# A change to a kernel

A Trainium2 kernel in Tile for eight cores. Each change is traced through the code before it is run; then its result is given, and at the end why.

## The inputs

From the reference program:

~~~python
kernel_name = 'mk_adaln_d2_jaxref_r8_11a483'
~~~

The reference program's inputs, by name, type and shape, before any split over the cores:

~~~text
L0_attn_inputs: bfloat16 [8, 1024, 128]
L0_attn_Wq: bfloat16 [128, 32]
L0_attn_Wk: bfloat16 [128, 32]
L0_attn_Wvdown: bfloat16 [128, 32]
L0_attn_Wvup: bfloat16 [32, 128]
L0_ffn_Wg: bfloat16 [128, 128]
L0_ffn_bg: bfloat16 [128]
L0_ffn_We: bfloat16 [8, 128, 128]
L0_ffn_be: bfloat16 [8, 128]
L0_c: bfloat16 [8, 128]
L0_wmod: bfloat16 [128, 768]
L1_attn_Wq: bfloat16 [128, 128]
L1_attn_Wk: bfloat16 [128, 128]
L1_attn_Wv: bfloat16 [128, 128]
L1_attn_Wout: bfloat16 [128, 128]
L1_attn_bout: bfloat16 [128]
L1_ffn_W1: bfloat16 [8, 512, 128]
L1_ffn_b1: bfloat16 [8, 512]
L1_ffn_W2: bfloat16 [8, 128, 512]
L1_ffn_b2: bfloat16 [8, 128]
L1_c: bfloat16 [8, 128]
L1_wmod: bfloat16 [128, 768]
~~~

## The kernel

This version passes the check below.

~~~python
import heapq
import numpy as np
import concourse.bass as bass
import concourse.tile as tile
from concourse import mybir
F32 = mybir.dt.float32
BF = mybir.dt.bfloat16
F16 = mybir.dt.float16
U32 = mybir.dt.uint32
ALU = mybir.AluOpType
ACTF = mybir.ActivationFunctionType
AX = mybir.AxisListType
ALL8 = ("core_a", "core_b", "hbm")
NEG = -1e30
EPS = 1e-5
def input_shard_spec():
    return {
        "L0_attn_inputs": (ALL8, None, None),
        "L0_c": (ALL8, None),
        "L1_c": (ALL8, None),
        "L1_ffn_W1": (ALL8, None, None),
        "L1_ffn_b1": (ALL8, None),
        "L1_ffn_W2": (ALL8, None, None),
        "L1_ffn_b2": (ALL8, None),
    }
def _constants():
    ident = np.eye(128, dtype=np.float32)
    cmask = np.where(np.arange(128)[None, :] > np.arange(128)[:, None], NEG, 0.0).astype(np.float32)
    iota8 = np.tile(np.arange(8, dtype=np.float32), (128, 1))
    hm = (np.arange(128)[:, None] // 8 == np.arange(16)[None, :]).astype(np.float32)
    return np.concatenate([ident, cmask, iota8, hm], 1).astype(np.float32)
def kernel(tc, ins, outs):
    nc = tc.nc
    out = outs[0]
    V, S, P, T = nc.vector, nc.scalar, nc.gpsimd, nc.tensor
    consts_np = _constants()
    NC = consts_np.shape[1]
    ctab = nc.inline_tensor(consts_np)
    with (
        tc.sbuf_pool(name="w", bufs=1) as w,
        tc.sbuf_pool(name="big", bufs=1) as big,
        tc.sbuf_pool(name="wk", bufs=4) as wk,
        tc.sbuf_pool(name="pp", bufs=4) as pp,
        tc.psum_pool(name="ps", bufs=1) as ps,
    ):
        mode = {"start": True, "n": 0}
        def mt(dt=F32):
            cols = 512 if dt == F32 else 1024
            if mode["start"]:
                mode["n"] += 1
                if mode["n"] % 7 not in (3, 6):
                    return ps.tile([128, cols], dt, name="mx", tag="mx", bufs=5, offset=4096)
            return ps.tile([128, cols], dt, name="m", tag="m", bufs=2, offset=0)
        S.preload_act_table_set("natural_log_exp_and_others")
        wz = w.tile([128, 512], BF, name="wz")
        V.memset(wz[:], 0.0)
        fz = ps.tile([128, 512], F32, name="fz", tag="fz", bufs=1, offset=14336)
        def warm(n):
            for _ in range(n):
                T.matmul(fz[:], lhsT=wz[:, 0:128], rhs=wz[:], start=True, stop=True)
        regions = [tc.manual_schedule(engines={mybir.EngineType.PE})]
        regions[0].__enter__()
        warm(11)
        x = big.tile([128, 8, 128], BF, name="x")
        cst = w.tile([128, NC], F32, name="cst")
        csil = w.tile([128, 2], BF, name="csil")
        wm = [w.tile([128, 768], BF, name=f"wm{i}") for i in range(2)]
        xin = ins["L0_attn_inputs"][0].rearrange("(c p) d -> p c d", p=128)
        nc.sync.dma_start(out=x[:, 0:4, :], in_=xin[:, 0:4, :])
        nc.scalar.dma_start(out=wm[0][:], in_=ins["L0_wmod"][:])
        nc.sync.dma_start(out=csil[:, 0:1], in_=ins["L0_c"][:].rearrange("a p -> p a"))
        nc.scalar.dma_start(out=cst[:], in_=ctab[:])
        nc.sync.dma_start(out=x[:, 4:8, :], in_=xin[:, 4:8, :])
        nc.sync.dma_start(out=csil[:, 1:2], in_=ins["L1_c"][:].rearrange("a p -> p a"))
        wq0 = w.tile([128, 96], BF, name="wq0")
        nc.gpsimd.dma_start(out=wq0[:, 0:32], in_=ins["L0_attn_Wq"][:])
        nc.gpsimd.dma_start(out=wq0[:, 32:64], in_=ins["L0_attn_Wk"][:])
        nc.gpsimd.dma_start(out=wq0[:, 64:96], in_=ins["L0_attn_Wvdown"][:])
        wvup = w.tile([32, 128], BF, name="wvup")
        nc.gpsimd.dma_start(out=wvup[:], in_=ins["L0_attn_Wvup"][:])
        wgb = w.tile([128, 128], BF, name="wgb")
        nc.sync.dma_start(out=wgb[:], in_=ins["L0_ffn_Wg"][:])
        we = w.tile([128, 8, 128], BF, name="we")
        nc.sync.dma_start(out=we[:], in_=ins["L0_ffn_We"][:].rearrange("e d f -> d e f"))
        bgp = w.tile([128, 128], BF, name="bgp")
        bep = w.tile([128, 128], BF, name="bep")
        P.memset(bgp[:], 0.0)
        P.memset(bep[:], 0.0)
        nc.gpsimd.dma_start(out=bgp[0:1, :], in_=ins["L0_ffn_bg"][:].rearrange("(a b) -> a b", a=1))
        nc.gpsimd.dma_start(out=bep[0:8, :], in_=ins["L0_ffn_be"][:])
        wl1 = w.tile([128, 4, 128], BF, name="wl1")
        for n, k in enumerate(("Wq", "Wk", "Wv", "Wout")):
            nc.sync.dma_start(out=wl1[:, n, :], in_=ins["L1_attn_" + k][:])
        nc.sync.dma_start(out=wm[1][:], in_=ins["L1_wmod"][:])
        bout = w.tile([128, 128], BF, name="bout")
        nc.sync.dma_start(out=bout[:], in_=ins["L1_attn_bout"][:].rearrange("(a b) -> a b", a=1).to_broadcast([128, 128]))
        b2b = w.tile([128, 128], BF, name="b2b")
        nc.sync.dma_start(out=b2b[:], in_=ins["L1_ffn_b2"][:].to_broadcast([128, 128]))
        w1 = w.tile([128, 4, 128], BF, name="w1")
        nc.sync.dma_start(out=w1[:], in_=ins["L1_ffn_W1"][0].rearrange("(n p) h -> p n h", p=128))
        w2 = w.tile([128, 512], BF, name="w2")
        nc.sync.dma_start(out=w2[:], in_=ins["L1_ffn_W2"][0])
        b1 = w.tile([128, 4], BF, name="b1")
        nc.sync.dma_start(out=b1[:], in_=ins["L1_ffn_b1"][:].rearrange("a (n p) -> p (a n)", p=128))
        identf = cst[:, 0:128]
        cmf = cst[:, 128:256]
        iota8 = cst[:, 256:264]
        hmf = cst[:, 264:280]
        identb = w.tile([128, 128], BF, name="identb")
        V.tensor_copy(identb[:], identf)
        identh = w.tile([128, 128], F16, name="identh")
        S.copy(identh[:], identf)
        cmb = w.tile([128, 128], BF, name="cmb")
        S.copy(cmb[:], cmf)
        onesb = w.tile([128, 128], BF, name="onesb")
        V.memset(onesb[:], 1.0)
        e0 = w.tile([128, 128], BF, name="e0")
        V.memset(e0[:], 0.0)
        V.memset(e0[0:1, :], 1.0)
        epst = w.tile([128, 1], F32, name="epst")
        V.memset(epst[:], EPS)
        mhalf = w.tile([128, 1], F32, name="mhalf")
        V.memset(mhalf[:], -0.5)
        m8p = w.tile([128, 4, 128], BF, name="m8p")
        def ln_stats(src, n, tag, act):
            mv = wk.tile([128, n, 2], F32, name="mv" + tag)
            for c in range(n):
                st = wk.tile([128, 6], F32, name="st" + tag)
                V.bn_stats(st[:], src(c))
                V.bn_aggr(mv[:, c, :], st[:])
            rs = wk.tile([128, n], F32, name="rs" + tag)
            if act:
                S.activation(rs[:], mv[:, :, 1], ACTF.Ln, bias=epst[:])
                S.activation(rs[:], rs[:], ACTF.Exp, scale=-0.5)
            else:
                P.tensor_scalar(rs[:], mv[:, :, 1], EPS, 1.0, op0=ALU.add, op1=ALU.mult)
                P.tensor_tensor(rs[:], rs[:], mhalf[:, 0:1].to_broadcast([128, n]), op=ALU.pow)
            return mv, rs
        sil = w.tile([128, 2], F32, name="sil")
        sils = w.tile([128, 2, 2], BF, name="sils")
        colm, gate = [], []
        def silu(l):
            sl = slice(l, l + 1)
            S.activation(sil[:, sl], csil[:, sl], ACTF.Exp, scale=-1.0)
            V.tensor_scalar(sil[:, sl], sil[:, sl], 1.0, None, op0=ALU.add)
            V.reciprocal(sil[:, sl], sil[:, sl])
            V.tensor_tensor(sil[:, sl], sil[:, sl], csil[:, sl], op=ALU.mult)
            V.tensor_copy(sils[:, l, 0:1], sil[:, sl])
            V.tensor_tensor(sils[:, l, 1:2], sil[:, sl], sils[:, l, 0:1], op=ALU.subtract)
        def modulation(l):
            pm = mt()
            for n, k in enumerate((0, 1, 3, 4)):
                for j in range(2):
                    T.matmul(pm[:, n:n + 1], lhsT=wm[l][:, 128 * k:128 * k + 128], rhs=sils[:, l, j:j + 1], start=j == 0, stop=j == 1)
            cm = w.tile([128, 4], F32, name=f"colm{l}")
            V.tensor_copy(cm[:, 0:4:2], pm[:, 0:4:2])
            V.tensor_scalar(cm[:, 1:4:2], pm[:, 1:4:2], 1.0, None, op0=ALU.add)
            colm.append(cm)
            silb = w.tile([128, 2, 128], BF, name=f"silb{l}")
            V.tensor_copy(silb[:], sils[:, l, :].rearrange("p (a b) -> p a b", b=1).to_broadcast([128, 2, 128]))
            pg = mt()
            for n, k in enumerate((2, 5)):
                for j in range(2):
                    T.matmul(pg[:, 128 * n:128 * n + 128], lhsT=silb[:, j, :], rhs=wm[l][:, 128 * k:128 * k + 128], start=j == 0, stop=j == 1)
            g = w.tile([128, 256], F32, name=f"gate{l}")
            sg = wk.tile([128, 256], F32, name="sg")
            if l == 0:
                V.tensor_scalar(sg[:], pg[:, 0:256], 0.0, 2.0, op0=ALU.is_ge, op1=ALU.mult)
                V.tensor_scalar(sg[:], sg[:], -1.0, None, op0=ALU.add)
                V.tensor_tensor(g[:], pg[:, 0:256], sg[:], op=ALU.mult)
                V.scalar_tensor_tensor(g[:], g[:], 0.25, sg[:], op0=ALU.max, op1=ALU.mult)
            else:
                gs = wk.tile([128, 256], F32, name="gs", bufs=1)
                S.copy(gs[:], pg[:, 0:256])
                P.tensor_scalar(sg[:], gs[:], 0.0, 2.0, op0=ALU.is_ge, op1=ALU.mult)
                P.tensor_scalar(sg[:], sg[:], -1.0, 1.0, op0=ALU.add, op1=ALU.mult)
                P.tensor_tensor(g[:], gs[:], sg[:], op=ALU.mult)
                P.tensor_scalar(g[:], g[:], 0.25, 1.0, op0=ALU.max, op1=ALU.mult)
                P.tensor_tensor(g[:], g[:], sg[:], op=ALU.mult)
            gate.append(g)
        silu(0)
        modulation(0)
        wq3 = w.tile([128, 96], BF, name="wq3")
        wk3 = w.tile([128, 96], BF, name="wk3")
        P.tensor_copy(wq3[:].rearrange("p (r d) -> p r d", r=3), wq0[:, 0:32].rearrange("p (r d) -> p r d", r=1).to_broadcast([128, 3, 32]))
        P.tensor_copy(wk3[:].rearrange("p (r d) -> p r d", r=3), wq0[:, 32:64].rearrange("p (r d) -> p r d", r=1).to_broadcast([128, 3, 32]))
        pw0 = mt(BF)
        T.transpose(pw0[0:32, 0:128], wq0[:, 64:96], identb[:])
        wvdT = w.tile([32, 128], BF, name="wvdT")
        V.tensor_copy(wvdT[:], pw0[0:32, 0:128])
        pwc = mt()
        T.matmul(pwc[:, 0:128], lhsT=wvdT[:], rhs=wvup[:], start=True, stop=True)
        wc = w.tile([128, 128], F32, name="wc")
        V.tensor_tensor(wc[:], pwc[:, 0:128], gate[0][:, 0:128], op=ALU.mult)
        hT = big.tile([128, 1024], F32, name="hT")
        Qst = big.tile([96, 1024], BF, name="Qst")
        Kst = big.tile([96, 1024], BF, name="Kst")
        Vh = big.tile([128, 8, 128], BF, name="Vh")
        Vl = big.tile([128, 8, 128], BF, name="Vl")
        hh = big.tile([128, 1024], BF, name="hh")
        hl = big.tile([128, 1024], BF, name="hl")
        def norm_t(half):
            sl = slice(512 * half, 512 * half + 512)
            mv, rs = ln_stats(lambda c: x[:, 4 * half + c, :], 4, "a", True)
            pt = mt()
            if half:
                nmr = wk.tile([128, 4], F32, name="nmr")
                V.scalar_tensor_tensor(nmr[:], mv[:, :, 0], -1.0, rs[:], op0=ALU.mult, op1=ALU.mult)
            for cc in range(4):
                c = half * 4 + cc
                xn = wk.tile([128, 128], F32, name="xn")
                if half == 0:
                    V.tensor_scalar(xn[:], x[:, c, :], mv[:, cc, 0:1], rs[:, cc:cc + 1], op0=ALU.subtract, op1=ALU.mult)
                else:
                    S.activation(xn[:], x[:, c, :], ACTF.Identity, scale=rs[:, cc:cc + 1], bias=nmr[:, cc:cc + 1])
                T.transpose(pt[:, 128 * cc:128 * cc + 128], xn[:], identf)
            S.activation(hh[:, sl], pt[:], ACTF.Identity, scale=colm[0][:, 1:2], bias=colm[0][:, 0:1])
            V.tensor_scalar(hT[:, sl], pt[:], colm[0][:, 1:2], colm[0][:, 0:1], op0=ALU.mult, op1=ALU.add)
            (P if half else V).tensor_tensor(hl[:, sl], hT[:, sl], hh[:, sl], op=ALU.subtract)
        Qf = big.tile([32, 512], F32, name="Qf")
        Kf = big.tile([96, 512], F32, name="Kf")
        def proj_qk(half):
            sl = slice(512 * half, 512 * half + 512)
            nq = 96 if half else 32
            pk = mt()
            pq = mt()
            T.matmul(pk[0:96, :], lhsT=wk3[:], rhs=hh[:, sl], start=True, stop=False)
            T.matmul(pq[0:nq, :], lhsT=wq3[:, 0:nq], rhs=hh[:, sl], start=True, stop=False)
            T.matmul(pk[0:96, :], lhsT=wk3[:], rhs=hl[:, sl], start=False, stop=True)
            T.matmul(pq[0:nq, :], lhsT=wq3[:, 0:nq], rhs=hl[:, sl], start=False, stop=True)
            if half:
                S.copy(Kst[:, sl], pk[0:96, :])
                V.tensor_tensor(Kst[64:96, sl], pk[64:96, :], Kst[64:96, sl], op=ALU.subtract)
                S.copy(Qst[:, sl], pq[0:96, :])
                V.tensor_tensor(Qst[32:64, sl], pq[32:64, :], Qst[32:64, sl], op=ALU.subtract)
            else:
                S.copy(Kf[:], pk[0:96, :])
                V.tensor_copy(Qf[:], pq[0:32, :])
        def split_k():
            P.tensor_copy(Kst[:, 0:512], Kf[:])
            P.tensor_tensor(Kst[64:96, 0:512], Kf[64:96, :], Kst[64:96, 0:512], op=ALU.subtract)
        def proj_v(half):
            pv = mt()
            for cc in range(4):
                T.matmul(pv[:, 128 * cc:128 * cc + 128], lhsT=hT[:, 512 * half + 128 * cc:512 * half + 128 * cc + 128], rhs=wc[:], start=True, stop=True)
            vhs = Vh[:, 4 * half:4 * half + 4, :].rearrange("p a b -> p (a b)")
            S.copy(vhs, pv[:])
            V.tensor_tensor(Vl[:, 4 * half:4 * half + 4, :].rearrange("p a b -> p (a b)"), pv[:], vhs, op=ALU.subtract)
        vrb = w.tile([128, 7, 128], F32, name="vrb")
        def v_sums():
            pr = mt()
            for b in range(1, 8):
                T.matmul(pr[:, 0:128], lhsT=onesb[:], rhs=Vh[:, b, :], start=b == 1, stop=b == 7)
            V.tensor_copy(vrb[:, 0, :], pr[:, 0:128])
            cs = w.tile([128, 7, 128], F32, name="cs")
            for a, b in ((1, 4), (4, 7)):
                pr = mt()
                T.matmul(pr[:, 0:128 * (b - a)], lhsT=onesb[:], rhs=Vh[:, a:b, :].rearrange("p a b -> p (a b)"), start=True, stop=True)
                S.copy(cs[:, a:b, :].rearrange("p a b -> p (a b)"), pr[:, 0:128 * (b - a)])
            for i in range(1, 7):
                P.tensor_tensor(vrb[:, i, :], vrb[:, i - 1, :], cs[:, i, :], op=ALU.subtract)
        wgf = w.tile([128, 128], F32, name="wgf")
        P.tensor_copy(wgf[:], wgb[:])
        hm = w.tile([128, 16, 128], BF, name="hm")
        wT = w.tile([128, 4, 128], BF, name="wT")
        boutg = w.tile([128, 128], F32, name="boutg")
        def l1_weights():
            silu(1)
            modulation(1)
            P.tensor_copy(hm[:], hmf.rearrange("p (a b) -> p a b", b=1).to_broadcast([128, 16, 128]))
            pw = mt(BF)
            for n in range(4):
                T.transpose(pw[:, 128 * n:128 * n + 128], wl1[:, n, :], identb[:])
            V.tensor_copy(wT[:, 0:3, :], pw[:, 0:384].rearrange("p (a b) -> p a b", a=3))
            V.tensor_tensor(wT[:, 3, :], pw[:, 384:512], gate[1][:, 0:128], op=ALU.mult)
            P.tensor_tensor(boutg[:], bout[:], gate[1][:, 0:128], op=ALU.mult)
        def ffn_weights(fw):
            pw2 = mt(BF)
            for n in range(4):
                T.transpose(pw2[:, 128 * n:128 * n + 128], w2[:, 128 * n:128 * n + 128], identb[:])
            w2T = w.tile([128, 512], BF, name="w2T")
            V.tensor_copy(w2T[:], pw2[:, 0:512])
            pf = mt()
            for n in range(4):
                T.matmul(pf[:, 0:128], lhsT=w1[:, n, :], rhs=w2T[:, 128 * n:128 * n + 128], start=n == 0, stop=n == 3)
            wf = w.tile([128, 128], BF, name="wf")
            V.tensor_tensor(wf[:], pf[:, 0:128], gate[1][:, 128:256], op=ALU.mult)
            b1b = w.tile([128, 4, 128], BF, name="b1b")
            P.tensor_copy(b1b[:], b1[:].rearrange("p (a b) -> p a b", b=1).to_broadcast([128, 4, 128]))
            pb = mt()
            for n in range(4):
                T.matmul(pb[:, 0:128], lhsT=b1b[:, n, :], rhs=w2T[:, 128 * n:128 * n + 128], start=n == 0, stop=n == 3)
            bff = w.tile([128, 128], F32, name="bff")
            V.tensor_tensor(bff[:], pb[:, 0:128], b2b[:], op=ALU.add)
            P.tensor_tensor(bff[:], bff[:], gate[1][:, 128:256], op=ALU.mult)
            fw[0], fw[1] = wf, bff
        SC = float(32 ** -0.5)
        x2 = big.tile([128, 8, 128], F32, name="x2")
        x2b = big.tile([128, 8, 128], F32, name="x2b")
        QT = big.tile([128, 16, 1024], BF, name="QT")
        KT = big.tile([128, 1024], BF, name="KT")
        V1 = big.tile([128, 8, 16, 9], BF, name="V1")
        def l0_chunk(i, early):
            def evac(o_, i_):
                if early:
                    S.copy(o_, i_)
                else:
                    V.tensor_copy(o_, i_)
            def evac_mod(o_, i_, sc, bi):
                if early:
                    S.activation(o_, i_, ACTF.Identity, scale=sc, bias=bi)
                else:
                    V.tensor_scalar(o_, i_, sc, bi, op0=ALU.mult, op1=ALU.add)
            qs = slice(128 * i, 128 * i + 128)
            W = 128 * (i + 1)
            S2 = wk.tile([128, 1024], F32, name="S2", bufs=3)
            m = wk.tile([128, 2], F32, name="mx")
            npc = (W + 511) // 512
            for pc in range(npc):
                w0, w1_ = 512 * pc, min(W, 512 * pc + 512)
                n = w1_ - w0
                pS = mt()
                last = pc == npc - 1
                if i < 4:
                    T.matmul(pS[:, 0:n], lhsT=Qf[:, qs], rhs=Kf[0:32, 0:n], start=True, stop=False)
                else:
                    T.matmul(pS[:, 0:n], lhsT=Qst[:, qs], rhs=Kst[:, w0:w1_], start=True, stop=not last)
                if last:
                    T.matmul(pS[:, n - 128:n], lhsT=identb[:], rhs=cmb[:], start=False, stop=True)
                tz = wk.tile([128, 512], BF, name="tz")
                V.tensor_scalar(tz[:, 0:n], pS[:, 0:n], 0.0, NEG, op0=ALU.is_equal, op1=ALU.mult)
                V.tensor_tensor_reduce(S2[:, w0:w1_], in0=pS[:, 0:n], in1=tz[:, 0:n], scale=1.0,
                                       scalar=(-3e38 if pc == 0 else m[:, 0:1]), op0=ALU.add, op1=ALU.max,
                                       accum_out=m[:, pc:pc + 1])
            mx = m[:, npc - 1:npc]
            nm = wk.tile([128, 1], F32, name="nm")
            V.tensor_scalar(nm[:], mx, -SC, 0.0, op0=ALU.mult, op1=ALU.add)
            yield
            l = wk.tile([128, 1], F32, name="l")
            Pr = wk.tile([128, 1024], F16, name="Pr", bufs=3)
            S.activation(Pr[:, 0:W], S2[:, 0:W], ACTF.Exp, scale=SC, bias=nm[:], accum_out=l[:])
            f = wk.tile([128, 1], F32, name="f")
            P.tensor_scalar(f[:], mx, -1e29, 1.0, op0=ALU.is_lt, op1=ALU.mult)
            if i < 7:
                l2 = wk.tile([128, 1], F32, name="l2")
                P.tensor_scalar(l2[:], f[:], float(1024 - W), l[:], op0=ALU.mult, op1=ALU.add)
                l = l2
            yield
            pt = mt(F16)
            for b in range(i + 1):
                T.transpose(pt[:, 128 * b:128 * b + 128], Pr[:, 128 * b:128 * b + 128], identh[:])
            PT = wk.tile([128, 1024], F16, name="PT", bufs=3)
            evac(PT[:, 0:W], pt[:, 0:W])
            yield
            pa = mt()
            for b in range(i + 1):
                T.matmul(pa[:, 0:128], lhsT=PT[:, 128 * b:128 * b + 128], rhs=Vh[:, b, :], start=b == 0, stop=False)
                T.matmul(pa[:, 0:128], lhsT=PT[:, 128 * b:128 * b + 128], rhs=Vl[:, b, :], start=False, stop=b == i)
            rl = wk.tile([128, 1], F32, name="rl")
            V.reciprocal(rl[:], l[:])
            x1 = wk.tile([128, 128], F32, name="x1")
            if i < 7:
                A = wk.tile([128, 128], F32, name="A")
                V.scalar_tensor_tensor(A[:], vrb[:, i, :], f[:], pa[:, 0:128], op0=ALU.mult, op1=ALU.add)
                V.scalar_tensor_tensor(x1[:], A[:], rl[:], x[:, i, :], op0=ALU.mult, op1=ALU.add)
            else:
                V.scalar_tensor_tensor(x1[:], pa[:, 0:128], rl[:], x[:, i, :], op0=ALU.mult, op1=ALU.add)
            mv, rs = ln_stats(lambda c: x1[:], 1, "b", early)
            xn = wk.tile([128, 128], F32, name="xn2")
            V.tensor_scalar(xn[:], x1[:], mv[:, 0, 0:1], rs[:], op0=ALU.subtract, op1=ALU.mult)
            yield
            pt = mt()
            T.transpose(pt[:, 0:128], xn[:], identf)
            h2 = wk.tile([128, 128], F32, name="h2")
            evac_mod(h2[:], pt[:, 0:128], colm[0][:, 3:4], colm[0][:, 2:3])
            h2b = wk.tile([128, 128], BF, name="h2b")
            P.tensor_copy(h2b[:], h2[:])
            yield
            pl = mt()
            T.matmul(pl[:, 0:128], lhsT=h2[:], rhs=wgf[:], start=True, stop=False)
            T.matmul(pl[:, 0:128], lhsT=e0[:], rhs=bgp[:], start=False, stop=True)
            mx8 = wk.tile([128, 8], F32, name="mx8")
            V.max(mx8[:], pl[:, 0:128])
            ix8 = wk.tile([128, 8], U32, name="ix8")
            V.max_index(ix8[:], mx8[:], pl[:, 0:128])
            ng = wk.tile([128, 1], F32, name="ng")
            V.tensor_scalar(ng[:], mx8[:, 0:1], -1.0, 0.0, op0=ALU.mult, op1=ALU.add)
            yield
            je = wk.tile([128, 128], F32, name="je")
            pz = wk.tile([128, 1], F32, name="pz")
            S.activation(je[:], pl[:, 0:128], ACTF.Exp, bias=ng[:], accum_out=pz[:])
            pr_ = wk.tile([128, 1], F32, name="pr_")
            V.reciprocal(pr_[:], pz[:])
            V.tensor_single_scalar(ix8[:, 0:1], ix8[:, 0:1], 7, op=ALU.bitwise_and)
            ixf = wk.tile([128, 1], F32, name="ixf")
            V.tensor_copy(ixf[:], ix8[:, 0:1])
            m8 = wk.tile([128, 8], F32, name="m8")
            V.tensor_scalar(m8[:], iota8, ixf[:], pr_[:], op0=ALU.is_equal, op1=ALU.mult)
            mp = m8p[:, i % 4, :]
            P.tensor_copy(mp[:, 0:8], m8[:])
            yield
            pmt = mt(BF)
            T.transpose(pmt[:, 0:128], mp, identb[:])
            m8T = wk.tile([128, 128], BF, name="m8T")
            evac(m8T[:], pmt[:, 0:128])
            gm = wk.tile([128, 8, 128], BF, name="gm")
            for hf in range(2):
                pg = mt()
                T.matmul(pg[:], lhsT=h2b[:], rhs=we[:, 4 * hf:4 * hf + 4, :].rearrange("p a b -> p (a b)"), start=True, stop=True)
                if early and hf:
                    for e in range(4, 8):
                        S.activation(gm[:, e, :], pg[:, 128 * e - 512:128 * e - 384], ACTF.Copy, scale=m8[:, e:e + 1])
                    continue
                V.tensor_tensor(gm[:, 4 * hf:4 * hf + 4, :], pg[:].rearrange("p (a b) -> p a b", a=4),
                                m8[:, 4 * hf:4 * hf + 4].rearrange("p (a b) -> p a b", b=1).to_broadcast([128, 4, 128]),
                                op=ALU.mult)
            yield
            py = mt()
            for e in range(8):
                T.matmul(py[:, 0:128], lhsT=identb[:], rhs=gm[:, e, :], start=e == 0, stop=False)
            T.matmul(py[:, 0:128], lhsT=m8T[:], rhs=bep[:], start=False, stop=True)
            yg = wk.tile([128, 128], F32, name="yg")
            V.scalar_tensor_tensor(yg[:], py[:, 0:128], 0.0, gate[0][:, 128:256], op0=ALU.max, op1=ALU.mult)
            V.tensor_tensor(x2[:, i, :], yg[:], x1[:], op=ALU.add)
            P.tensor_tensor(x2b[:, i, :], x2[:, i, :], boutg[:], op=ALU.add)
            mv, rs = ln_stats(lambda c: x2[:, i, :], 1, "c", early)
            xb = wk.tile([128, 128], BF, name="xb")
            V.tensor_scalar(xb[:], x2[:, i, :], mv[:, 0, 0:1], rs[:], op0=ALU.subtract, op1=ALU.mult)
            yield
            ptb = mt(BF)
            T.transpose(ptb[:, 0:128], xb[:], identb[:])
            hb = wk.tile([128, 128], BF, name="hb")
            evac_mod(hb[:], ptb[:, 0:128], colm[1][:, 1:2], colm[1][:, 0:1])
            yield
            pqk = mt()
            T.matmul(pqk[:, 0:128], lhsT=wT[:, 0, :], rhs=hb[:], start=True, stop=True)
            T.matmul(pqk[:, 128:256], lhsT=wT[:, 1, :], rhs=hb[:], start=True, stop=True)
            T.matmul(pqk[:, 256:384], lhsT=hb[:], rhs=wT[:, 2, :], start=True, stop=True)
            qb = wk.tile([128, 128], BF, name="qb")
            evac(qb[:], pqk[:, 0:128])
            evac(KT[:, qs], pqk[:, 128:256])
            evac(V1[:, i, :, 0:8], pqk[:, 256:384].rearrange("p (h d) -> p h d", h=16))
            for eng, h0 in ((V, 0), (P, 10)):
                h1 = 10 if h0 == 0 else 16
                eng.tensor_tensor(QT[:, h0:h1, qs], qb[:].rearrange("p (a b) -> p a b", a=1).to_broadcast([128, h1 - h0, 128]), hm[:, h0:h1, :], op=ALU.mult)
        SC1 = float(8 ** -0.5)
        mine = big.tile([128, 8, 128], BF, name="mine")
        def exps(pS):
            Pt = pp.tile([128, 1024], BF, name="Pt")
            S.activation(Pt[:], pS[:], ACTF.Exp, scale=SC1)
            return Pt
        def tail(i, acc, co, last):
            a3 = acc[:, co:co + 144].rearrange("p (h d) -> p h d", h=16)
            r16 = wk.tile([128, 16], F32, name="r16")
            V.reciprocal(r16[:], a3[:, :, 8])
            an = wk.tile([128, 16, 8], BF, name="an")
            V.tensor_tensor(an[:], a3[:, :, 0:8], r16[:].rearrange("p (a b) -> p a b", b=1).to_broadcast([128, 16, 8]), op=ALU.mult)
            yield
            pt = mt(BF)
            T.transpose(pt[:, 0:128], an[:].rearrange("p a b -> p (a b)"), identb[:])
            aT = wk.tile([128, 128], BF, name="aT")
            V.tensor_copy(aT[:], pt[:, 0:128])
            yield
            py = mt()
            T.matmul(py[:, 0:128], lhsT=aT[:], rhs=wT[:, 3, :], start=True, stop=True)
            x3 = wk.tile([128, 128], F32, name="x3")
            V.tensor_tensor(x3[:], py[:, 0:128], x2b[:, i, :], op=ALU.add)
            mv, rs = ln_stats(lambda c: x3[:], 1, "d", last)
            x3b = wk.tile([128, 128], F32, name="x3b")
            P.tensor_tensor(x3b[:], x3[:], fw[1][:], op=ALU.add)
            xb = wk.tile([128, 128], BF, name="xb2")
            V.tensor_scalar(xb[:], x3[:], mv[:, 0, 0:1], rs[:], op0=ALU.subtract, op1=ALU.mult)
            yield
            ptb = mt(BF)
            T.transpose(ptb[:, 0:128], xb[:], identb[:])
            hb = wk.tile([128, 128], BF, name="hb2")
            V.tensor_scalar(hb[:], ptb[:, 0:128], colm[1][:, 3:4], colm[1][:, 2:3], op0=ALU.mult, op1=ALU.add)
            yield
            pz_ = mt()
            T.matmul(pz_[:, 0:128], lhsT=hb[:], rhs=fw[0][:], start=True, stop=True)
            V.tensor_tensor(mine[:, i, :], pz_[:, 0:128], x3b[:], op=ALU.add)
            if i in (2, 5):
                gather(i - 2, i + 1)
            elif i > 5:
                gather(i, i + 1)
        def gather(c0, c1):
            n = c1 - c0
            ev = big.tile([128, 8, n * 128], BF, name=f"every{c0}")
            mh = mine[:, c0:c1, :].rearrange("p a b -> p (a b)")
            with tc.collective(replica_groups=[list(range(8))], shared_outs=[ev[:]], sems=1) as cc:
                (recv,) = cc.sems
                inc = cc.remote_dma_broadcast_einops(ev[:], mh, remote_sem=recv, repeat="R p f -> S p R f")
                cc.wait_inc(recv, inc, acquire=[ev[:]])
            for c in range(n):
                nc.sync.dma_start(out=out[:, 128 * (c0 + c):128 * (c0 + c) + 128, :].rearrange("r p d -> p r d"),
                                  in_=ev[:, :, 128 * c:128 * c + 128])
        accs = {}
        pend = []
        done = {}
        def pv(t):
            qc, kc, h0, Pt = t
            acc, co, first = accs[qc]
            for jj in range(8):
                h = h0 + jj
                st = accs["fresh"].pop(id(acc), False)
                T.matmul(acc[:, co + 9 * h:co + 9 * h + 9], lhsT=Pt[:, 128 * jj:128 * jj + 128], rhs=V1[:, kc, h, :],
                         start=st, stop=done[qc] == 15 and jj == 7, skip_group_check=True)
            done[qc] += 1
            if done[qc] == 16:
                finish_chunk(qc)
        accs["fresh"] = {}
        def finish_chunk(qc):
            g = tail(qc, accs[qc][0], accs[qc][1], qc == 7)
            for dt in TAIL:
                at(clock["t"] + dt, lambda: next(g, None))
        def open_acc(qcs):
            acc = ps.tile([128, 512], F32, name="acc", tag="acc", bufs=2, offset=12288)
            accs["fresh"][id(acc)] = True
            for n, qc in enumerate(qcs):
                accs[qc] = (acc, 144 * n, n == 0)
                done[qc] = 0
        def unit(u):
            qc, kc, h0 = u
            pS = ps.tile([128, 1024], F32, name="pS", tag="S", bufs=2, offset=4096)
            for jj in range(2):
                T.matmul(pS[:, 512 * jj:512 * jj + 512], lhsT=KT[:, 128 * kc:128 * kc + 128],
                         rhs=QT[:, h0 + 4 * jj:h0 + 4 * jj + 4, 128 * qc:128 * qc + 128], start=True, stop=True)
            Pt = exps(pS)
            pend.append((qc, kc, h0, Pt))
            if len(pend) > 2:
                pv(pend.pop(0))
        heap = []
        clock = {"t": 0.0, "seq": 0}
        TAIL = (0.0, 1.2, 2.4, 5.0, 6.2)
        EARLY = (0.0, 1.2, 1.8, 2.5, 5.7, 6.4, 7.3, 8.0, 9.8, 12.0, 12.6)
        LATE = (0.0, 3.8, 5.6, 7.0, 10.6, 11.8, 14.0, 15.8, 18.0, 21.0, 22.2)
        T0 = 24.5
        START = (9.8, 11.3, 14.0, 20.0, 32.0, 46.0, 59.0, 71.0)
        UNIT = 0.95
        def at(t, fn):
            clock["seq"] += 1
            heapq.heappush(heap, (t, clock["seq"], fn))
        def run():
            while heap:
                t, _, fn = heapq.heappop(heap)
                clock["t"] = t
                fn()
        pairs = []
        for t in range(6):
            pairs += [(q, t) for q in range(t)] + [(t, k) for k in range(t + 1)]
        pairs += [(q, k) for q in range(6) for k in (6, 7)]
        pairs += [(q, k) for q in (6, 7) for k in range(8)]
        units = [(q, k, h0) for q, k in pairs for h0 in (0, 8)]
        def issue(u):
            if u[0] not in accs:
                open_acc({0: (0, 1, 2), 3: (3, 4, 5)}.get(u[0], (u[0],)))
            unit(u)
            if u == units[-1]:
                while pend:
                    pv(pend.pop(0))
        fw = {}
        norm_t(0)
        warm(4)
        at(7.2, lambda: proj_qk(0))
        at(8.3, lambda: norm_t(1))
        at(8.6, lambda: proj_v(0))
        at(10.8, lambda: proj_v(1))
        at(10.9, lambda: P.memset(m8p[:], 0.0))
        at(12.0, v_sums)
        at(13.0, l1_weights)
        at(14.0, lambda: P.memset(V1[:], 1.0))
        at(14.1, split_k)
        at(19.0, lambda: proj_qk(1))
        for n in range(17):
            at(7.5 + n, lambda: warm(2))
        for i in range(8):
            g = l0_chunk(i, i < 3)
            for dt in (EARLY if i < 3 else LATE):
                at(START[i] + dt, lambda g=g: next(g, None))
        def steady():
            mode["start"] = False
            regions.append(tc.manual_schedule(engines={mybir.EngineType.Activation}))
            regions[1].__enter__()
        at(T0 - 0.01, steady)
        at(T0 + 10.0, lambda: ffn_weights(fw))
        ready = [START[i] + (EARLY if i < 3 else LATE)[-1] + 0.05 for i in range(8)]
        tu = T0
        for u in units:
            tu = max(tu + UNIT, ready[u[0]], ready[u[1]])
            at(tu, lambda u=u: issue(u))
        run()
        for m in reversed(regions):
            m.__exit__(None, None, None)
~~~

## The check

Each version is built for the chip and then run in the instruction-level simulator with its race detector on. The run must end, and the outputs must be finite and agree with the reference within bounds. A version can fail by a data race, a semaphore race, a deadlock, NaN or inf, wrong values, a read of memory that it has not written, or a refusal by the build. The simulator fills memory that was never written with NaN and refuses most reads of bytes that still belong to an earlier tile. Tile gives a tile its slot at its first write; tiles of one tag take their slots in the order in which the code first writes them, while other ready work may be reordered; a deadlock over slots is found when the kernel is built.

## Change 1, to the kernel above

~~~diff
--- before.py
+++ after.py
@@ -60,6 +60,8 @@
                 T.matmul(fz[:], lhsT=wz[:, 0:128], rhs=wz[:], start=True, stop=True)
         regions = [tc.manual_schedule(engines={mybir.EngineType.PE})]
         regions[0].__enter__()
+        front = tc.manual_schedule(engines={mybir.EngineType.DVE, mybir.EngineType.Activation})
+        front.__enter__()
         warm(11)
         x = big.tile([128, 8, 128], BF, name="x")
         cst = w.tile([128, NC], F32, name="cst")
@@ -107,11 +109,8 @@
         iota8 = cst[:, 256:264]
         hmf = cst[:, 264:280]
         identb = w.tile([128, 128], BF, name="identb")
-        V.tensor_copy(identb[:], identf)
         identh = w.tile([128, 128], F16, name="identh")
-        S.copy(identh[:], identf)
         cmb = w.tile([128, 128], BF, name="cmb")
-        S.copy(cmb[:], cmf)
         onesb = w.tile([128, 128], BF, name="onesb")
         V.memset(onesb[:], 1.0)
         e0 = w.tile([128, 128], BF, name="e0")
@@ -156,6 +155,7 @@
             V.tensor_copy(cm[:, 0:4:2], pm[:, 0:4:2])
             V.tensor_scalar(cm[:, 1:4:2], pm[:, 1:4:2], 1.0, None, op0=ALU.add)
             colm.append(cm)
+        def modulation_gate(l):
             silb = w.tile([128, 2, 128], BF, name=f"silb{l}")
             V.tensor_copy(silb[:], sils[:, l, :].rearrange("p (a b) -> p a b", b=1).to_broadcast([128, 2, 128]))
             pg = mt()
@@ -178,20 +178,22 @@
                 P.tensor_scalar(g[:], g[:], 0.25, 1.0, op0=ALU.max, op1=ALU.mult)
                 P.tensor_tensor(g[:], g[:], sg[:], op=ALU.mult)
             gate.append(g)
+        stats = [None, None]
+        stats[0] = ln_stats(lambda c: x[:, c, :], 4, "a", True)
         silu(0)
-        modulation(0)
         wq3 = w.tile([128, 96], BF, name="wq3")
         wk3 = w.tile([128, 96], BF, name="wk3")
         P.tensor_copy(wq3[:].rearrange("p (r d) -> p r d", r=3), wq0[:, 0:32].rearrange("p (r d) -> p r d", r=1).to_broadcast([128, 3, 32]))
         P.tensor_copy(wk3[:].rearrange("p (r d) -> p r d", r=3), wq0[:, 32:64].rearrange("p (r d) -> p r d", r=1).to_broadcast([128, 3, 32]))
-        pw0 = mt(BF)
-        T.transpose(pw0[0:32, 0:128], wq0[:, 64:96], identb[:])
-        wvdT = w.tile([32, 128], BF, name="wvdT")
-        V.tensor_copy(wvdT[:], pw0[0:32, 0:128])
-        pwc = mt()
-        T.matmul(pwc[:, 0:128], lhsT=wvdT[:], rhs=wvup[:], start=True, stop=True)
         wc = w.tile([128, 128], F32, name="wc")
-        V.tensor_tensor(wc[:], pwc[:, 0:128], gate[0][:, 0:128], op=ALU.mult)
+        def v_weights():
+            pw0 = mt(BF)
+            T.transpose(pw0[0:32, 0:128], wq0[:, 64:96], identb[:])
+            wvdT = w.tile([32, 128], BF, name="wvdT")
+            V.tensor_copy(wvdT[:], pw0[0:32, 0:128])
+            pwc = mt()
+            T.matmul(pwc[:, 0:128], lhsT=wvdT[:], rhs=wvup[:], start=True, stop=True)
+            V.tensor_tensor(wc[:], pwc[:, 0:128], gate[0][:, 0:128], op=ALU.mult)
         hT = big.tile([128, 1024], F32, name="hT")
         Qst = big.tile([96, 1024], BF, name="Qst")
         Kst = big.tile([96, 1024], BF, name="Kst")
@@ -199,43 +201,48 @@
         Vl = big.tile([128, 8, 128], BF, name="Vl")
         hh = big.tile([128, 1024], BF, name="hh")
         hl = big.tile([128, 1024], BF, name="hl")
-        def norm_t(half):
-            sl = slice(512 * half, 512 * half + 512)
-            mv, rs = ln_stats(lambda c: x[:, 4 * half + c, :], 4, "a", True)
-            pt = mt()
-            if half:
-                nmr = wk.tile([128, 4], F32, name="nmr")
-                V.scalar_tensor_tensor(nmr[:], mv[:, :, 0], -1.0, rs[:], op0=ALU.mult, op1=ALU.mult)
-            for cc in range(4):
-                c = half * 4 + cc
-                xn = wk.tile([128, 128], F32, name="xn")
-                if half == 0:
-                    V.tensor_scalar(xn[:], x[:, c, :], mv[:, cc, 0:1], rs[:, cc:cc + 1], op0=ALU.subtract, op1=ALU.mult)
-                else:
-                    S.activation(xn[:], x[:, c, :], ACTF.Identity, scale=rs[:, cc:cc + 1], bias=nmr[:, cc:cc + 1])
-                T.transpose(pt[:, 128 * cc:128 * cc + 128], xn[:], identf)
-            S.activation(hh[:, sl], pt[:], ACTF.Identity, scale=colm[0][:, 1:2], bias=colm[0][:, 0:1])
-            V.tensor_scalar(hT[:, sl], pt[:], colm[0][:, 1:2], colm[0][:, 0:1], op0=ALU.mult, op1=ALU.add)
-            (P if half else V).tensor_tensor(hl[:, sl], hT[:, sl], hh[:, sl], op=ALU.subtract)
         Qf = big.tile([32, 512], F32, name="Qf")
         Kf = big.tile([96, 512], F32, name="Kf")
-        def proj_qk(half):
+        wqf = w.tile([128, 32], F32, name="wqf")
+        wkf = w.tile([128, 96], F32, name="wkf")
+        P.tensor_copy(wkf[:], wk3[:])
+        P.tensor_copy(wqf[:], wq3[:, 0:32])
+        def normed(half):
+            mv, rs = stats[half]
+            xs = []
+            for cc in range(4):
+                xn = wk.tile([128, 128], F32, name="xn", bufs=8)
+                V.tensor_scalar(xn[:], x[:, 4 * half + cc, :], mv[:, cc, 0:1], rs[:, cc:cc + 1], op0=ALU.subtract, op1=ALU.mult)
+                xs.append(xn)
+            return xs
+        def norm_t(half, xs):
             sl = slice(512 * half, 512 * half + 512)
-            nq = 96 if half else 32
+            pt = mt()
+            for cc in range(4):
+                T.transpose(pt[:, 128 * cc:128 * cc + 128], xs[cc][:], identf)
+            S.activation(hT[:, sl], pt[:], ACTF.Identity, scale=colm[0][:, 1:2], bias=colm[0][:, 0:1])
+        def proj_qk0():
+            pk = mt()
+            pq = mt()
+            T.matmul(pk[0:96, :], lhsT=wkf[:], rhs=hT[:, 0:512], start=True, stop=True)
+            T.matmul(pq[0:32, :], lhsT=wqf[:], rhs=hT[:, 0:512], start=True, stop=True)
+            S.copy(Kf[:], pk[0:96, :])
+            V.tensor_copy(Qf[:], pq[0:32, :])
+        def proj_qk1():
+            sl = slice(512, 1024)
+            P.tensor_copy(hh[:, sl], hT[:, sl])
+            P.tensor_tensor(hl[:, sl], hT[:, sl], hh[:, sl], op=ALU.subtract)
+            yield
             pk = mt()
             pq = mt()
             T.matmul(pk[0:96, :], lhsT=wk3[:], rhs=hh[:, sl], start=True, stop=False)
-            T.matmul(pq[0:nq, :], lhsT=wq3[:, 0:nq], rhs=hh[:, sl], start=True, stop=False)
+            T.matmul(pq[0:96, :], lhsT=wq3[:], rhs=hh[:, sl], start=True, stop=False)
             T.matmul(pk[0:96, :], lhsT=wk3[:], rhs=hl[:, sl], start=False, stop=True)
-            T.matmul(pq[0:nq, :], lhsT=wq3[:, 0:nq], rhs=hl[:, sl], start=False, stop=True)
-            if half:
-                S.copy(Kst[:, sl], pk[0:96, :])
-                V.tensor_tensor(Kst[64:96, sl], pk[64:96, :], Kst[64:96, sl], op=ALU.subtract)
-                S.copy(Qst[:, sl], pq[0:96, :])
-                V.tensor_tensor(Qst[32:64, sl], pq[32:64, :], Qst[32:64, sl], op=ALU.subtract)
-            else:
-                S.copy(Kf[:], pk[0:96, :])
-                V.tensor_copy(Qf[:], pq[0:32, :])
+            T.matmul(pq[0:96, :], lhsT=wq3[:], rhs=hl[:, sl], start=False, stop=True)
+            S.copy(Kst[:, sl], pk[0:96, :])
+            V.tensor_tensor(Kst[64:96, sl], pk[64:96, :], Kst[64:96, sl], op=ALU.subtract)
+            S.copy(Qst[:, sl], pq[0:96, :])
+            V.tensor_tensor(Qst[32:64, sl], pq[32:64, :], Qst[32:64, sl], op=ALU.subtract)
         def split_k():
             P.tensor_copy(Kst[:, 0:512], Kf[:])
             P.tensor_tensor(Kst[64:96, 0:512], Kf[64:96, :], Kst[64:96, 0:512], op=ALU.subtract)
@@ -267,6 +274,7 @@
         def l1_weights():
             silu(1)
             modulation(1)
+            modulation_gate(1)
             P.tensor_copy(hm[:], hmf.rearrange("p (a b) -> p a b", b=1).to_broadcast([128, 16, 128]))
             pw = mt(BF)
             for n in range(4):
@@ -356,6 +364,7 @@
             for b in range(i + 1):
                 T.matmul(pa[:, 0:128], lhsT=PT[:, 128 * b:128 * b + 128], rhs=Vh[:, b, :], start=b == 0, stop=False)
                 T.matmul(pa[:, 0:128], lhsT=PT[:, 128 * b:128 * b + 128], rhs=Vl[:, b, :], start=False, stop=b == i)
+            yield
             rl = wk.tile([128, 1], F32, name="rl")
             V.reciprocal(rl[:], l[:])
             x1 = wk.tile([128, 128], F32, name="x1")
@@ -532,8 +541,8 @@
         heap = []
         clock = {"t": 0.0, "seq": 0}
         TAIL = (0.0, 1.2, 2.4, 5.0, 6.2)
-        EARLY = (0.0, 1.2, 1.8, 2.5, 5.7, 6.4, 7.3, 8.0, 9.8, 12.0, 12.6)
-        LATE = (0.0, 3.8, 5.6, 7.0, 10.6, 11.8, 14.0, 15.8, 18.0, 21.0, 22.2)
+        EARLY = (0.0, 1.2, 1.8, 2.5, 3.2, 5.7, 6.4, 7.3, 8.0, 9.8, 12.0, 12.6)
+        LATE = (0.0, 3.8, 5.6, 7.0, 7.3, 10.6, 11.8, 14.0, 15.8, 18.0, 21.0, 22.2)
         T0 = 24.5
         START = (9.8, 11.3, 14.0, 20.0, 32.0, 46.0, 59.0, 71.0)
         UNIT = 0.95
@@ -559,20 +568,34 @@
                 while pend:
                     pv(pend.pop(0))
         fw = {}
-        norm_t(0)
-        warm(4)
-        at(7.2, lambda: proj_qk(0))
-        at(8.3, lambda: norm_t(1))
-        at(8.6, lambda: proj_v(0))
-        at(10.8, lambda: proj_v(1))
-        at(10.9, lambda: P.memset(m8p[:], 0.0))
-        at(12.0, v_sums)
-        at(13.0, l1_weights)
-        at(14.0, lambda: P.memset(V1[:], 1.0))
-        at(14.1, split_k)
-        at(19.0, lambda: proj_qk(1))
-        for n in range(17):
-            at(7.5 + n, lambda: warm(2))
+        modulation(0)
+        xs = [normed(0)]
+        warm(3)
+        norm_t(0, xs[0])
+        V.tensor_copy(identb[:], identf)
+        stats[1] = ln_stats(lambda c: x[:, 4 + c, :], 4, "e", True)
+        warm(2)
+        modulation_gate(0)
+        xs.append(normed(1))
+        v_weights()
+        S.copy(cmb[:], cmf)
+        S.copy(identh[:], identf)
+        proj_qk0()
+        norm_t(1, xs[1])
+        front.__exit__(None, None, None)
+        warm(2)
+        proj_v(0)
+        at(START[0] + 1.5, lambda: proj_v(1))
+        at(START[0] + 1.3, lambda: P.memset(m8p[:], 0.0))
+        at(START[0] + 2.7, v_sums)
+        at(START[0] + 3.6, l1_weights)
+        at(START[0] + 4.0, lambda: P.memset(V1[:], 1.0))
+        at(START[0] + 4.1, split_k)
+        qk1 = proj_qk1()
+        at(START[0] + 4.2, lambda: next(qk1, None))
+        at(START[0] + 9.0, lambda: next(qk1, None))
+        for n in range(14):
+            at(START[0] + n, lambda: warm(2))
         for i in range(8):
             g = l0_chunk(i, i < 3)
             for dt in (EARLY if i < 3 else LATE):
~~~

### Trace

1. The hunks in order.
 - A `front` region over DVE and Activation is opened inside the PE region.
 - The copies into `identb`, `identh` and `cmb` leave their old place.
 - `modulation` is split; `silb`, `pg` and `gate` go to `modulation_gate`.
 - `stats[0]` is taken before `silu(0)`, and `modulation(0)` moves to the end of the code.
 - `pw0`, `pwc`, `wvdT` and the write of `wc` move into `v_weights`.
 - New `wqf` [128,32] and `wkf` [128,96] appear in fp32. `norm_t` and `proj_qk` are rewritten, `xn` gets `bufs=8`, and `nmr` goes.
 - `l1_weights` calls both modulation halves.
 - `l0_chunk` gains a `yield` after the `pa` matmuls; `EARLY` and `LATE` each gain an entry.
 - The start of the schedule is rewritten, which renumbers several `mt()` calls; a call's number decides its tag, `mx` (5 bufs) or `m` (2 bufs).

2. Names and first reads. `identb` is written by `V.tensor_copy(identb[:], identf)` before `v_weights()` transposes with it. `cmb` and `identh` are written by `S.copy` before any chunk runs; chunk 0 starts at heap time 9.8. `gate[0]` is appended by `modulation_gate(0)` before `v_weights` reads it, and `colm[0]` by `modulation(0)` before `norm_t(0)`. `gate[1]` and `colm[1]` come from `l1_weights` at 13.4; `boutg` is first read at 19.6. Every read has an earlier writer in the code.

3. Halves of the large buffers. Does anything still read `hh[:, 0:512]` or `hl[:, 0:512]`, which nobody writes now? `proj_qk0` uses `hT[:, 0:512]`; `proj_qk1` uses `sl = slice(512, 1024)` and writes both `hh` and `hl` there first; `proj_v` reads `hT`. `Qst[:, 0:512]` is unwritten too, but chunks with i < 4 use `Qf`, and chunks from 4 read columns from 512. `Kst[:, 0:512]` comes from `split_k` at 13.9, and chunk 4 starts at 32. No unwritten byte is read.

4. Arithmetic. `wkf` copies the three-fold `wk3`, so `pk[0:96, :]` holds K three times, as `split_k` wants; `wqf` is one copy, as `Qf[32]` wants. The first-half projections now multiply in fp32 in place of two bf16 terms, which is no less exact. For the second half, `hh` is the rounding of `hT` and `hl` the rest, both on GpSimd from SBUF. `hT` is `scale*pt+bias` on ScalarE. The values stay those of the formula. The outputs of one bank are [96,512] and [32,512] fp32, 2 KiB per partition, each with `start=True, stop=True`.

5. Order in `front`: can the three fixed queues wait in a ring?
 - ACT: two DMAs, Ln and Exp of stats 0, Exp of silu, `hT` half 0, Ln and Exp of stats 1, `cmb`, `identh`, `Kf`, `hT` half 1.
 - DVE: memsets, stats 0, silu, `colm` from `pm`, four `xn`, `identb`, stats 1, `silb` and gate, four `xn`, `wvdT`, `wc`, `Qf`.
 - PE: warm, `pm`, four transposes, `pg`, `pw0`, `pwc`, `pk`, `pq`, four transposes, then `pv`.
 
 `hT` half 0 needs the transposes, which need `xn`, which need stats 0 and x. The second `xn` group needs stats 1 from ACT, which waits for `hT` half 0 and for the stats 1 operations, earlier on DVE. PE's `pwc` needs `wvdT`, behind the second `xn` on DVE; those need nothing later on PE. Each edge points to earlier work.

6. PSUM slots in `front`. The numbers are `pm` 1, `pt` 2, `pg` 3, `pw0` 4, `pwc` 5, `pk` 6, `pq` 7, `pt` 8, `pv` 9. Numbers 3 and 6 take `m`; 1, 2, 4, 5, 7 fill the five `mx` slots. Number 8 needs one back, and `pm` was freed by the two `colm` operations that DVE issues long before. Number 9 takes the slot of 2, freed by `hT` half 0. No allocation waits on its own future.

7. The new `yield`. Chunk 0 has `pa` (number 14, `mx`) at 12.3; `v_sums` follows at 12.5 with numbers 15, 16 (`mx`) and 17 (`m`); the reader `V.scalar_tensor_tensor(A[:], vrb[:, i, :], f[:], pa[:, 0:128]` is coded at 13.0. So `vrb` is written first. Could `v_sums` starve because `pa` is held until `vrb` exists? Only `pa`, 15 and 16 need `mx` at once, and the earlier `mx` tiles have readers that do not depend on `vrb`. The suspicion closes on the count of five slots.

8. Segments. There are now eleven yields, twelve segments; `EARLY` counts 0.0, 1.2, 1.8, 2.5, 3.2, 5.7, 6.4, 7.3, 8.0, 9.8, 12.0, 12.6, twelve, and `LATE` also twelve. The last entries are unchanged, so `ready` still follows the write of `KT`, `QT` and `V1`.

9. Other middle trips. `proj_v(1)` at 11.3 precedes `v_sums`, which reads `Vh[:, 1:8]`. The `m8p` memset at 11.1 precedes the first `mp` copy at 17.1, and the `V1` memset at 13.8 precedes its first fill at 22.4. Chunk 2 has `pa` as number 27 (`m`) from 16.5 to 17.2; the next `m` tile is 31 at 17.8, and 24 has its reader in its own segment. It closes.

10. Steady state: every `mt` takes `m`, two slots, and ACT is fixed. Chunk 3 holds `pa` from 27.0 to 27.3, chunk 4 from 39.0 to 39.3, chunk 7 from 78.0 to 78.3. `pl` is held over 31.8–34, 43.8–46, 57.8–60, 70.8–73 and 82.8–85, so the two do not meet. Even where a tail tile met `pa`, its readers are on DVE, which is not fixed then, and they need only `l`, `f`, `vrb` and `x`, all earlier.

11. `fz` at offset 14336 overlaps the second `acc` slot. The last `warm` is at 9.8 + 13 = 22.8, before 24.49, so its release is in time. `fz` and the `acc` tile do not hold the bank at the same time.

12. Space. `xn` adds 2048 B, `wqf` and `wkf` 512 B, the tag `e` statistics 384 B, and `nmr` returns 128 B: about 2.8 KB. The total before is near 202,700 B; the Trainium skill's SBUF page leaves about 208 KiB (212,992 B) usable. About 7 KB remains.

13. Regions. `front` closes while only PE's outer region is open, and the Activation region opens later, so the nesting is proper. How the builder realises a region over two engines is not printed.

14. Weighing. Nothing found fails. The riskiest new access is the late read of `pa` beside `vrb`; the line `at(START[0] + 2.7, v_sums)`, ahead of the segment at 3.2, closes it. The forecast is a pass, with the remaining doubt on slot order and the fixed queues.

Verdict before the run: it passes the check (chance of passing: 85 in 100).

### Result

The version passed the check.

## Why change 1 passed

A near version read memory that it had not written, or went out of bounds:

~~~text
concourse.bass_interp.WorkerFailure: Worker process crashed during simulation: 1 (exit code 1), 2 (exit code 1), 3 (exit code 1), 4 (exit code 1), 5 (exit code 1), 6 (exit code 1), 7 (exit code 1), 8 (exit code 1)
Worker 1 raised RuntimeError: Attempt to read data for sbuf tensor vrb_227 (id: 54) accessed memory that's uninitialized
(The other workers' errors are in this exception's `raised`, and on stderr.)
~~~

From that version to this one:

~~~diff
--- before.py
+++ after.py
@@ -365,4 +365,5 @@
                 T.matmul(pa[:, 0:128], lhsT=PT[:, 128 * b:128 * b + 128], rhs=Vh[:, b, :], start=b == 0, stop=False)
                 T.matmul(pa[:, 0:128], lhsT=PT[:, 128 * b:128 * b + 128], rhs=Vl[:, b, :], start=False, stop=b == i)
+            yield
             rl = wk.tile([128, 1], F32, name="rl")
             V.reciprocal(rl[:], l[:])
@@ -541,6 +542,6 @@
         clock = {"t": 0.0, "seq": 0}
         TAIL = (0.0, 1.2, 2.4, 5.0, 6.2)
-        EARLY = (0.0, 1.2, 1.8, 2.5, 5.7, 6.4, 7.3, 8.0, 9.8, 12.0, 12.6)
-        LATE = (0.0, 3.8, 5.6, 7.0, 10.6, 11.8, 14.0, 15.8, 18.0, 21.0, 22.2)
+        EARLY = (0.0, 1.2, 1.8, 2.5, 3.2, 5.7, 6.4, 7.3, 8.0, 9.8, 12.0, 12.6)
+        LATE = (0.0, 3.8, 5.6, 7.0, 7.3, 10.6, 11.8, 14.0, 15.8, 18.0, 21.0, 22.2)
         T0 = 24.5
         START = (9.8, 11.3, 14.0, 20.0, 32.0, 46.0, 59.0, 71.0)
@@ -585,7 +586,7 @@
         warm(2)
         proj_v(0)
-        at(START[0] + 1.2, lambda: proj_v(1))
+        at(START[0] + 1.5, lambda: proj_v(1))
         at(START[0] + 1.3, lambda: P.memset(m8p[:], 0.0))
-        at(START[0] + 2.6, v_sums)
+        at(START[0] + 2.7, v_sums)
         at(START[0] + 3.6, l1_weights)
         at(START[0] + 4.0, lambda: P.memset(V1[:], 1.0))
~~~

The riskiest spot is chunk 0's read of `vrb`, in `V.scalar_tensor_tensor(A[:], vrb[:, i, :], f[:], pa[:, 0:128], ...)`. Tile takes dependencies from the order in which the code issues accesses. A read issued before its writer therefore gets no wait on it, and the simulator fills unwritten memory with NaN and refuses most reads of it, this one included.

Chunk 0 starts at 9.8. In the near version the `pa` matmuls and this read form one segment, at 9.8 + 2.5 = 12.3. `v_sums` was queued at `START[0] + 2.6`, 12.4. The read was issued first, which matches the message "Attempt to read data for sbuf tensor vrb_227"; the message names the tensor only, but the other reads of `vrb`, in the chain inside `v_sums` and in the later chunks (chunk 1 at 11.3 + 2.5 = 13.8), are all issued after their writes, so chunk 0's read is the one refused.

Here the added `yield` puts the read into the segment at 3.2, 13.0. `v_sums` runs at 12.5 and has issued every `vrb` write by then. The later `v_sums` time is not what helps; the split is. Without it, 2.7 would still follow 2.5.

The kernel before the change was safe by `at(12.0, v_sums)`, ahead of 12.3. The order rule comes from the settled Tile behaviour and the code, the refusal from the message.

The trace in hindsight. The forecast was right. Step 7 decided it: it placed `pa` at 12.3, `v_sums` at 12.5 and the read at 13.0, and the recount gives the same times and tile numbers 14 to 17. Step 8's eleven yields and twelve entries also hold, as do the space figures of step 12 (about 202,700 bytes before, 2,816 added).

Step 11 covers only `fz`; the overlap of the `mx` slots with the `S` and `acc` offsets was not examined. Step 13 rests on left-out builder behaviour for a region over two engines. The pass settles that doubt, and the fixed-queue and slot-order doubts of step 14, for build and simulator; a chip run is not run.

To carry over. When a change re-times work that a Python heap issues, compute for each shared tile the issue time of its first write and first read, and check that the write comes first; Tile adds no wait for a writer issued after the read.
